# A change to a kernel

A Trainium2 kernel in raw Bass. Each change is traced through the code before it is run; then its result is given, and at the end why.

## The inputs

From the reference program:

~~~python
kernel_name = 'mk_flamingo_gated_d1_seqx_r8_f135c0'
~~~

The reference program's inputs, by name, type and shape:

~~~text
x: float32 [4, 256, 256]
ctx_1024: float32 [4, 256, 128]
g_xattn: float32 [1]
g_ffn: float32 [1]
L0_xattn_in_proj_w: float32 [256, 128]
L0_xattn_conv_w: float32 [256, 4]
L0_xattn_conv_b: float32 [256]
L0_xattn_x_proj_w: float32 [40, 256]
L0_xattn_dt_proj_w: float32 [256, 8]
L0_xattn_dt_proj_b: float32 [256]
L0_xattn_A_log: float32 [256, 16]
L0_xattn_D: float32 [256]
L0_ffn_w_gate: float32 [256, 1024]
L0_ffn_w_up: float32 [256, 1024]
L0_ffn_w_down: float32 [1024, 256]
~~~

## The kernel

This version passes the check below. Parts that the changes do not touch are left out, as marked.

~~~python
from contextlib import ExitStack
import concourse.bass as bass
from concourse import mybir
B, L, D_CTX, D_IN, NS, DR, TAPS, HID = 4, 256, 128, 256, 16, 8, 4, 1024
P = 128
C = D_IN // P
ES = P // NS
GROUPS = D_IN // ES
UNITS = GROUPS // 2
QUADS = 4
SETS = GROUPS // C // QUADS
KB = D_IN // P
IC = HID // (4 * P)
EPS = 1e-5
N_DECAY = 8
N_STATE = 4
N_PROD = 6
WORK = 3
WARM = 40
SPREAD_AHEAD = 4
T, A, V, G, S = "tensor", "scalar", "vector", "gpsimd", "sync"
ALL = (T, A, V, G, S)
FRONT = ("context", "conv", "gate_in", "b_wide", "c_wide", "step_low", "step", "softplus", "delta", "halves")
def order():
    steps = [(ALL, ("load",)), (ALL, ("masks",)), ((T, A), ("context", 0)), (ALL, ("taps",))]
    steps += [((T,), ("conv", 0, q)) for q in range(4)]
    steps += [((T, V), ("project",)), ((A,), ("gate_in", 0)), ((T, A, V), ("step_low", 0)), ((T, A), ("step", 0)),
              (ALL, ("softplus", 0)), ((A,), ("project",)), ((A,), ("tables",)), ((T, A), ("b_wide", 0)),
              (ALL, ("delta", 0)), ((A, V), ("halves", 0, 0)), ((A, V), ("halves", 0, 1)), ((T, A), ("c_wide", 0)),
              (ALL, ("ahead",)), ((V, G), ("context", 0)), (ALL, ("context", 1))]
    front = {n: [] for n in range(B * UNITS)}
    behind = {n: [] for n in range(B * UNITS)}
    def put(n, engines, *step):
        (front if step[0] in FRONT else behind)[n].append((engines, step))
    for b in range(B):
        first = UNITS * b
        n = first - UNITS
        if b >= 2:
            put(n - 5, ALL, "context", b)
        if b >= 1:
            for q in range(4):
                put(n + q + (1 if b == 1 else -2), (T,), "conv", b, q)
            late = b == 1
            put(n + 3 + late, (A,), "gate_in", b)
            put(n + 5 + late, (T, V), "step_low", b)
            put(n + 6 + late, (T,), "step", b)
            put(n + 6 + late, (A,), "softplus", b)
            put(n + 7 + late, (V, G), "softplus", b)
            put(n + 7 + late, (G,), "delta", b)
            put(n + 8, (T,), "b_wide", b)
            put(n + 9, (A,), "b_wide", b)
            put(n + 10, (A, V), "halves", b, 0)
            put(n + 11, (A, V, S), "halves", b, 1)
            put(n + 10, (T,), "c_wide", b)
            put(n + 11, (A,), "c_wide", b)
        if b == 0:
            put(12, (A,), "silu", -1)
            for i in range(4):
                put((1, 3, 13, 14)[i], (A, V, G), "split_up", i)
        n = first + UNITS
        put(first + 11, (V, G), "finish", b, 0)
# ... lines 62 to 93 left out
    last = B - 1
    before = last - 1
# ... lines 96 to 111 left out
def banks(steps):
    used, at = [[] for _ in range(WORK + 4)], {}
    for engines, s in steps:
        kind = s[0]
        if T not in engines:
            continue
        if kind in ("b_wide", "c_wide", "step_low") and s[1] == 0:
            keys, bank = [s], 0 if kind == "b_wide" else 1
        elif kind in ("context", "b_wide", "c_wide", "step_low", "step") or (kind == "conv" and s[2] == 0):
            keys, bank = [s[:2] if kind == "conv" else s], 2
        elif kind == "project":
            keys, bank = [("project", i) for i in range(3)], 0
        elif kind in ("residual", "normed"):
            keys, bank = [s], 0
        elif kind in ("gate", "up"):
# ... lines 127 to 142 left out
def group(k, half):
    within = k % (UNITS // C)
    quad = 2 * (within % 2) + half
    return quad * SETS + within // 2, quad
def gated_block(nc, x, ctx_in, g_mix, g_ffn, in_w, conv_w, conv_b, xproj_w, step_w, step_b, a_log, skip,
                w_gate, w_up, w_down, out):
    F32, BF16, F32R = mybir.dt.float32, mybir.dt.bfloat16, mybir.dt.float32r
    ALU, ACT = mybir.AluOpType, mybir.ActivationFunctionType
    STEPS = order()
    BANK = banks(STEPS)
    with ExitStack() as stack:
        def sb(name, shape, dt=F32):
            return stack.enter_context(nc.sbuf_tensor(name, shape, dt))
        def sem(name):
            return stack.enter_context(nc.semaphore(name))
# ... lines 158 to 168 left out
        up_raw = sb("up_raw", [P, KB, 2, HID])
        down_sb = sb("down_sb", [P, IC, 4, D_IN])
        ident = sb("ident", [P, P])
        plus_b = sb("plus_b", [P, P], BF16)
        minus_b = sb("minus_b", [P, P], BF16)
        spread_r = sb("spread_r", [P, ES, P], F32R)
        warm = sb("warm", [P, P], BF16)
        gather = sb("gather", [P, SETS, 32])
        power = sb("power", [P, C])
        in_taps = sb("in_taps", [P, TAPS, D_IN])
        xproj_t = sb("xproj_t", [P, C, DR + 2 * NS])
        b_wide = sb("b_wide", [P, C, P])
        c_wide = sb("c_wide", [P, C, P])
        step_wt = sb("step_wt", [DR, D_IN])
        a_exp = sb("a_exp", [P, GROUPS])
        a_neg = sb("a_neg", [P, GROUPS])
        gains = sb("gains", [P, 2])
        up_hi = sb("up_hi", [P, KB, 2, 4, D_IN], F32R)
        up_lo = sb("up_lo", [P, KB, 2, 4, D_IN], F32R)
        ctx_t = sb("ctx_t", [P, 2, TAPS - 1 + L])
        stats = sb("stats", [P, B, C, 6])
        moments = sb("moments", [P, B, C, 2])
        veps = sb("veps", [P, B, C])
        rstd = sb("rstd", [P, B, C])
        shift = sb("shift", [P, B, C])
        z_gate = sb("z_gate", [P, 2, C, L])
        u = sb("u", [P, 2, C, L])
        bc = sb("bc", [P, 2, 2, L])
        low = sb("low", [DR, 2, L])
        sp_abs = sb("sp_abs", [P, C, L])
        sp_exp = sb("sp_exp", [P, C, L])
        sp_pos = sb("sp_pos", [P, C, L])
        sp_ln = sb("sp_ln", [P, C, L])
        sp_back = sb("sp_back", [P, C, L])
        sp_lost = sb("sp_lost", [P, C, L])
        du_parts = sb("du_parts", [P, 2, C, L], F32R)
        delta = sb("delta", [P, C, L])
# ... lines 206 to 228 left out
        dec_ps = [stack.enter_context(nc.psum_tensor(f"dec_ps{i}", [P, 2, L], F32)) for i in range(2)]
        drv_ps = [stack.enter_context(nc.psum_tensor(f"drv_ps{i}", [P, 2, L], F32)) for i in range(2)]
        y_ps = stack.enter_context(nc.psum_tensor("y_ps", [P, C, L], F32))
        work = [stack.enter_context(nc.psum_tensor(f"work{i}", [P, 2, L], F32)) for i in range(WORK)]
# ... lines 233 to 238 left out
        warm_ready, blank, masks_ready, pads_ready = sem("warm_ready"), sem("blank"), sem("masks_ready"), sem("pads_ready")
        masks_cast, diags_ready, taps_ready = sem("masks_cast"), sem("diags_ready"), sem("taps_ready")
        project_ready, a_raw, a_ready, gains_ready = sem("project_ready"), sem("a_raw"), sem("a_ready"), sem("gains_ready")
        hi_ready, lo_ready = sem("hi_ready"), sem("lo_ready")
        filled = [sem(f"filled{i}") for i in range(WORK + 4)]
        ctx_turned = sem("ctx_turned")
        x_stats, x_moments, x_veps, x_rstd, x_shift = (sem(n) for n in ("x_stats", "x_moments", "x_veps", "x_rstd", "x_shift"))
        u_ready, z_ready, b_ready, c_ready, low_ready = (sem(n) for n in ("u_ready", "z_ready", "b_ready", "c_ready", "low_ready"))
        abs_ready, pos_ready, exp_ready, ln_ready = (sem(n) for n in ("abs_ready", "pos_ready", "exp_ready", "ln_ready"))
        back_ready, lost_ready, sum_ready, delta_ready, du_ready = (
            sem(n) for n in ("back_ready", "lost_ready", "sum_ready", "delta_ready", "du_ready"))
        delta_hi, delta_lo, du_hi, du_lo = (sem(n) for n in ("delta_hi", "delta_lo", "du_hi", "du_lo"))
        du_moved = sem("du_moved")
        zero_col = sem("zero_col")
        delta_spread, du_spread, decay_ready, drive_ready, scanned, prod_ready, summed = (
            sem(n) for n in ("delta_spread", "du_spread", "decay_ready", "drive_ready", "scanned", "prod_ready", "summed"))
# ... lines 255 to 261 left out
        def steps_of(engine):
            return [step for engines, step in STEPS if engine in engines]
        def has(eng, key):
            n, before, _ = BANK[key]
            eng.wait_ge(filled[n], before + 1)
            return work[n]
        def last_read(key):
            kind, b = key[0], key[1]
            if kind == "wins":
                return kept_ready, 8 * b + 4 * key[2] + 2 * key[3] + 2
            return {
                "taps": lambda: (taps_ready, b + 1), "project": lambda: (project_ready, b + 1),
                "context": lambda: (ctx_turned, b + 1), "conv": lambda: (u_ready, b + 1),
                "b_wide": lambda: (b_ready, b + 1), "c_wide": lambda: (c_ready, b + 1), "step_low": lambda: (low_ready, b + 1),
                "step": lambda: (pos_ready, b + 1), "residual": lambda: (x2_ready, C * (b + 1)),
                "normed": lambda: (xnt_lo_ready, b + 1), "gate": lambda: (gate_ready if b == B - 1 else gate_out, 4 * b + key[2] + 1),
                "up": lambda: (h_ready, 4 * b + key[2] + 1), "down": lambda: (result_ready, C * (b + 1) if len(key) == 2 else C * b + key[2] + 1),
            }[kind]()
        def direct(b, which):
            return which == 0 or b == 0
        def index(b, k):
            return UNITS * b + k
        @block.sync
        def _(sp):
# ... lines 286 to 289 left out
            sp.dma_start(step_w_sb[:], step_w.rearrange("(c p) r -> p c r", p=P)).then_inc(proj_loaded, 16)
            sp.dma_start(a_log_sb[:], a_log.rearrange("(g e) n -> g (e n)", e=ES)).then_inc(proj_loaded, 16)
            for dst, src in ((conv_b_sb, conv_b), (step_b_sb, step_b), (skip_sb, skip)):
                sp.dma_start(dst[:], src.rearrange("(c p) -> p c", p=P), allow_slow_non_contiguous=True).then_inc(small_loaded, 16)
            sp.dma_start(gains_sb[:, 0:1], g_mix[None, :].broadcast_to([P, 1])).then_inc(small_loaded, 16)
            sp.dma_start(gains_sb[:, 1:2], g_ffn[None, :].broadcast_to([P, 1])).then_inc(small_loaded, 16)
            sp.dma_start(x_sb[:, 0], x[0].rearrange("(c p) d -> p c d", p=P)).then_inc(x_loaded[0], 16)
            for b in range(1, B):
                sp.dma_start(ctx_sb[:, b], ctx_in[b].rearrange("(c p) d -> p c d", p=P)).then_inc(ctx_loaded[b], 16)
                sp.dma_start(x_sb[:, b], x[b].rearrange("(c p) d -> p c d", p=P)).then_inc(x_loaded[b], 16)
            sp.dma_start(up_raw[:, :, 0], w_gate.rearrange("(k p) i -> p k i", p=P)).then_inc(up_loaded, 16)
            sp.dma_start(up_raw[:, :, 1], w_up.rearrange("(k p) i -> p k i", p=P)).then_inc(up_loaded, 16)
            sp.dma_start(down_sb[:], w_down.rearrange("(c p j) n -> p c j n", p=P, j=4)).then_inc(down_loaded, 16)
            for step in steps_of(S):
                if step[0] == "halves":
                    b = step[1]
                    if b >= 2:
                        sp.wait_ge(du_spread, UNITS * (b - 1))
                    for part, ready in ((0, du_hi), (1, du_lo)):
                        sp.wait_ge(ready, b + 2)
# ... lines 310 to 321 left out
            for b in range(B):
                sp.wait_ge(stored[b], 16 if b < B - 1 else 32)
        @block.gpsimd
        def _(pool):
            for step in steps_of(G):
                kind, b = step[0], step[1] if len(step) > 1 else None
                if kind == "masks":
                    pool.memset(warm[:], 0.0).then_inc(warm_ready, 1)
                    pool.memset(ident[:], 0.0).then_inc(blank, 1)
                    pool.memset(ctx_t[:, :, 0:TAPS - 1], 0.0).then_inc(pads_ready, 1)
                    pool.memset(spread_f[:], 0.0).then_inc(blank, 1)
                    pool.memset(gather[:], 1.0).then_inc(blank, 1)
                    pool.memset(power[:], -0.5).then_inc(pads_ready, 1)
                    pool.memset(decay[:, :, :, 0:1], 0.0).then_inc(zero_col, 1)
                    pool.wait_ge(blank, 3)
                    pool.affine_select(out=ident[:], in_=ident[:], compare_op=ALU.not_equal, fill=1.0, base=0,
                                       pattern=[[-1, P]], channel_multiplier=1).then_inc(masks_ready, 1)
                    wide = spread_f[:].rearrange("p g (e n) -> p g e n", n=NS)
                    for rows, base in ((0, 0), (1, -64)):
                        pool.affine_select(out=wide, in_=wide, compare_op=ALU.not_equal, fill=1.0, base=base,
                                           pattern=[[-ES, ES], [-1, ES], [0, NS]],
                                           channel_multiplier=1).then_inc(masks_ready, 1)
                        pool.wait_ge(masks_ready, 2 + rows)
                    pool.affine_select(out=gather[:], in_=gather[:], compare_op=ALU.is_ge, fill=0.0, base=0,
                                       pattern=[[P, SETS], [-NS, 32]], channel_multiplier=1).then_inc(masks_ready, 1)
                    pool.wait_ge(masks_ready, 4)
                    pool.affine_select(out=gather[:], in_=gather[:], compare_op=ALU.is_ge, fill=0.0, base=NS - 1,
                                       pattern=[[-P, SETS], [NS, 32]], channel_multiplier=-1).then_inc(masks_ready, 1)
                elif kind == "context":
                    pool.wait_ge(pads_ready, 2)
                    pool.wait_ge(x_veps, b + 1)
                    pool.tensor_tensor(rstd[:, b], veps[:, b], power[:], ALU.pow).then_inc(x_rstd, 1)
                elif kind == "split_up":
                    k, w = divmod(step[1], 2)
                    if step[1] % 2:
                        continue
                    pool.wait_ge(hi_ready, step[1] + 1)
                    pool.tensor_tensor(up_lo[:, k, w], up_raw[:, k, w].rearrange("p (g j) -> p j g", j=4),
                                       up_hi[:, k, w].bitcast(F32), ALU.subtract).then_inc(lo_ready, 1)
                elif kind == "softplus":
                    pool.wait_ge(pos_ready, b + 1)
                    pool.wait_ge(lost_ready, b + 1)
                    pool.tensor_tensor(sp_abs[:], sp_pos[:], sp_lost[:], ALU.add).then_inc(sum_ready, 1)
                elif kind == "delta" and b:
# ... lines 366 to 368 left out
                    pool.wait_ge(delta_lo, 2 * b)
                    pool.tensor_tensor(delta[:], sp_abs[:], sp_ln[:], ALU.add).then_inc(delta_ready, 1)
                    pool.wait_ge(delta_ready, b + 1)
                    pool.wait_ge(du_hi, b + 1)
                    pool.wait_ge(du_lo, b + 1)
                    pool.tensor_tensor(du[:], delta[:], u[:, b % 2], ALU.mult).then_inc(du_ready, 1)
                elif kind == "unit":
                    n = index(*step[1:])
                    pool.wait_ge(scanned, n + 1)
                    pool.wait_ge(c_ready, b + 1)
                    if n >= N_PROD:
                        pool.wait_ge(summed, (n - N_PROD) // 2 + 1)
                    pool.tensor_tensor(prod[:, n % N_PROD], state[:, n % N_STATE],
                                       bc[:, b % 2, 1:2].broadcast_to([P, 2, L]), ALU.mult).then_inc(prod_ready, 1)
                elif kind == "finish":
                    n = C * b + step[2]
                    pool.wait_ge(skip_added, n + 1)
                    pool.wait_ge(z_ready, b + 1)
                    pool.tensor_tensor(mixed[:, step[2]], mixed[:, step[2]], z_gate[:, b % 2, step[2]],
                                       ALU.mult).then_inc(mixed_ready, 1)
# ... lines 389 to 392 left out
        def _(act):
            def decay_of(n):
# ... lines 395 to 398 left out
                if n >= N_DECAY:
                    act.wait_ge(scanned, n - N_DECAY + 1)
                for half in range(2):
                    g, _ = group(k, half)
# ... lines 403 to 405 left out
                last.then_inc(decay_ready, 1)
            for step in steps_of(A):
                kind, b = step[0], step[1] if len(step) > 1 else None
                if kind == "load":
                    act.preload_act_table_set("silu_and_others")
                elif kind == "masks":
                    act.wait_ge(masks_ready, 5)
                    act.activation(spread_r[:], spread_f[:], ACT.Copy).then_inc(masks_cast, 1)
                    act.activation(plus_b[:], ident[:], ACT.Copy).then_inc(masks_cast, 1)
                    act.activation(minus_b[:], ident[:], ACT.Copy, scale=-1.0).then_inc(masks_cast, 1)
                elif kind == "taps":
                    for i in range(2):
                        bank = has(act, ("taps", i))
                        act.activation(in_taps[:, 2 * i:2 * i + 2, :], bank[:], ACT.Copy).then_inc(taps_ready, 1)
                elif kind == "project":
                    act.wait_ge(project_ready, 2)
                    bank = has(act, ("project", 2))
                    act.activation(a_exp[:], bank[:, 0, 0:GROUPS], ACT.Copy).then_inc(project_ready, 1)
                elif kind == "context":
                    bank = has(act, step)
# ... lines 426 to 429 left out
                    act.activation(ctx_t[:, b % 2, TAPS - 1:], bank[:].rearrange("p a t -> p (a t)")[:, 0:L],
                                   ACT.Copy).then_inc(ctx_turned, 1)
                elif kind == "gate_in":
                    act.preload_act_table_set("silu_and_others")
# ... lines 434 to 437 left out
                    if b >= 2:
                        act.wait_ge(mixed_ready, C * (b - 1))
                    for c in range(C):
                        last = act.activation(u[:, b % 2, c], bank[:, c], ACT.Silu, bias=conv_b_sb[:, c:c + 1])
                    last.then_inc(u_ready, 1)
                    act.preload_act_table_set("natural_log_exp_and_others")
                elif kind in ("b_wide", "c_wide"):
                    bank = has(act, step)
                    i = 0 if kind == "b_wide" else 1
                    if b >= 2:
                        act.wait_ge((scanned, prod_ready)[i], UNITS * (b - 1))
                    act.activation(bc[:, b % 2, i], bank[:, 0], ACT.Copy).then_inc((b_ready, c_ready)[i], 1)
                elif kind == "softplus":
                    bank = has(act, ("step", b))
                    if b:
                        act.wait_ge(exp_ready, b)
                        act.wait_ge(lost_ready, b)
                        act.wait_ge(sum_ready, b)
# ... lines 456 to 466 left out
                elif kind == "halves":
                    src, ready, done = ((delta, delta_ready, delta_hi), (du, du_ready, du_hi))[step[2]]
                    act.wait_ge(ready, b + 1)
                    if direct(*step[1:]):
                        if b >= 2:
                            act.wait_ge(delta_spread, UNITS * (b - 1))
                        for q in range(2):
                            rows = slice(64 * q, 64 * q + 64)
                            act.activation((delta_h, du_h)[step[2]][rows, b % 2, q], src[rows], ACT.Copy).then_inc(done, 1)
                    else:
                        if b >= 2:
# ... lines 478 to 514 left out
                elif kind == "silu":
                    act.preload_act_table_set("silu_and_others")
                    for z in {-1: (0, 1), B - 2: ()}.get(b, (b + 2,)):
# ... lines 518 to 520 left out
                        for c in range(C):
                            last = act.activation(z_gate[:, z % 2, c], x_sb[:, z, c], ACT.Silu,
                                                  bias=shift[:, z, c:c + 1], scale=rstd[:, z, c:c + 1])
                        last.then_inc(z_ready, 1)
                    for i in range(4 if b >= 0 else 0):
                        act.wait_ge(gate_out, 4 * b + i + 1)
# ... lines 527 to 536 left out
        def _(dve):
            for step in steps_of(V):
                kind, b = step[0], step[1] if len(step) > 1 else None
                if kind == "taps":
                    dve.wait_ge(taps_loaded, 32)
                    dve.wait_ge(masks_ready, 1)
                    for c in range(C):
                        for k in range(TAPS):
                            last = dve.tensor_scalar(taps_d[:, c, k], ident[:], conv_w_sb[:, c, k:k + 1], None, ALU.mult)
                        last.then_inc(diags_ready, 1)
                elif kind == "project":
                    bank = has(dve, ("project", 0))
                    W = DR + 2 * NS
                    src = bank[:, :, 0:W]
                    dve.tensor_copy(xproj_t[:], src)
                    dve.tensor_copy(b_wide[:].rearrange("p c (e n) -> p c e n", n=NS),
                                    src[:, :, None, DR:DR + NS].broadcast_to([P, C, ES, NS]))
                    dve.tensor_copy(c_wide[:].rearrange("p c (e n) -> p c e n", n=NS),
                                    src[:, :, None, DR + NS:W].broadcast_to([P, C, ES, NS])).then_inc(project_ready, 1)
                    bank = has(dve, ("project", 1))
                    dve.tensor_copy(step_wt[:], bank[0:DR].rearrange("p a t -> p (a t)")[:, 0:D_IN]).then_inc(project_ready, 1)
                elif kind == "context":
                    dve.wait_ge(x_loaded[b], 16)
                    for c in range(C):
                        dve.bn_stats(stats[:, b, c], x_sb[:, b, c]).then_inc(x_stats, 1)
                    for c in range(C):
                        dve.wait_ge(x_stats, C * b + c + 1)
                        dve.bn_aggr(moments[:, b, c], stats[:, b, c]).then_inc(x_moments, 1)
                    dve.wait_ge(x_moments, C * (b + 1))
                    dve.tensor_scalar(veps[:, b], moments[:, b, :, 1], EPS, None, ALU.add).then_inc(x_veps, 1)
                    dve.wait_ge(x_rstd, b + 1)
                    dve.scalar_tensor_tensor(shift[:, b], moments[:, b, :, 0], -1.0, rstd[:, b], ALU.mult,
                                             ALU.mult).then_inc(x_shift, 1)
                elif kind == "step_low":
                    bank = has(dve, step)
                    dve.tensor_copy(low[:, b % 2], bank[0:DR, 0]).then_inc(low_ready, 1)
                elif kind == "split_up" and step[1] % 2:
                    k, w = divmod(step[1], 2)
                    dve.wait_ge(hi_ready, step[1] + 1)
                    dve.tensor_tensor(up_lo[:, k, w], up_raw[:, k, w].rearrange("p (g j) -> p j g", j=4),
                                      up_hi[:, k, w].bitcast(F32), ALU.subtract).then_inc(lo_ready, 1)
                elif kind == "softplus":
                    dve.wait_ge(exp_ready, b + 1)
                    dve.tensor_scalar(sp_back[:], sp_exp[:], 1.0, 1.0, ALU.add, ALU.subtract).then_inc(back_ready, 1)
                    dve.wait_ge(back_ready, b + 1)
                    if b:
                        dve.wait_ge(sum_ready, b)
                    dve.tensor_tensor(sp_lost[:], sp_exp[:], sp_back[:], ALU.subtract).then_inc(lost_ready, 1)
                elif kind == "delta" and b == 0:
                    dve.wait_ge(ln_ready, b + 1)
                    dve.wait_ge(sum_ready, b + 1)
                    dve.tensor_tensor(delta[:], sp_abs[:], sp_ln[:], ALU.add).then_inc(delta_ready, 1)
                    dve.wait_ge(delta_ready, 1)
                    dve.tensor_tensor(du[:], delta[:], u[:, 0], ALU.mult).then_inc(du_ready, 1)
                elif kind == "halves":
                    src, hi, done = ((delta, delta_hi, delta_lo), (du, du_hi, du_lo))[step[2]]
                    if direct(*step[1:]):
                        dst = (delta_h, du_h)[step[2]]
                        for q in range(2):
                            dve.wait_ge(hi, 2 * b + q + 1)
                            rows, other = slice(64 * q, 64 * q + 64), slice(64 - 64 * q, 128 - 64 * q)
                            dve.tensor_tensor(dst[other, b % 2, q], src[rows], dst[rows, b % 2, q].bitcast(F32),
                                              ALU.subtract).then_inc(done, 1)
                    else:
                        dve.wait_ge(hi, b + 2)
                        dve.tensor_tensor(du_parts[:, 1], src[:], du_parts[:, 0].bitcast(F32), ALU.subtract).then_inc(done, 1)
                elif kind == "unit":
                    n = index(*step[1:])
                    dve.wait_ge(du_spread, n + 1)
                    dve.wait_ge(b_ready, b + 1)
                    drive = drv_ps[n % 2]
                    dve.tensor_tensor(drive[:], drive[:], bc[:, b % 2, 0:1].broadcast_to([P, 2, L]),
                                      ALU.mult).then_inc(drive_ready, 1)
                    dve.wait_ge(drive_ready, n + 1)
                    dve.wait_ge(decay_ready, n + 1)
                    if n >= N_STATE:
                        dve.wait_ge(prod_ready, n - N_STATE + 1)
                    dve.tensor_tensor_scan(state[:, n % N_STATE].rearrange("p a t -> p (a t)"),
                                           decay[:, n % N_DECAY].rearrange("p a t -> p (a t)"),
                                           drive[:].rearrange("p a t -> p (a t)"), 0.0, ALU.mult,
                                           ALU.add).then_inc(scanned, 1)
                elif kind == "finish":
                    c = step[2]
                    n = C * b + c
                    dve.wait_ge(summed, UNITS // 2 // C * (n + 1))
                    dve.wait_ge(u_ready, b + 1)
                    if b:
                        has(dve, ("residual", b - 1))
# ... lines 625 to 694 left out
        def _(pe):
            def take(key):
                n, _, prior = BANK[key]
                if prior:
                    pe.wait_ge(*last_read(prior))
                return work[n]
            def spread(n, src, dst, ready):
                b, k = divmod(n, UNITS)
                c = k // (UNITS // C)
                for half in range(2):
                    g, quad = group(k, half)
                    last = pe.matmul(dst[n % 2][:, half], spread_r[:, g % ES], src[:, b % 2, quad // 2, c],
                                     start=True, stop=True)
                last.then_inc(ready, 1)
            def spread_delta(n):
                if n % UNITS == 0:
                    pe.wait_ge(delta_hi, 2 * (n // UNITS + 1))
                    pe.wait_ge(delta_lo, 2 * (n // UNITS + 1))
                if n >= 2:
                    pe.wait_ge(decay_ready, n - 1)
                spread(n, delta_h, dec_ps, delta_spread)
            def spread_du(n):
                if n % UNITS == 0:
                    if n == 0:
                        pe.wait_ge(du_hi, 2)
                        pe.wait_ge(du_lo, 2)
                    else:
                        pe.wait_ge(du_moved, 64 * (n // UNITS))
                if n >= 2:
                    pe.wait_ge(scanned, n - 1)
                spread(n, du_h, drv_ps, du_spread)
            def sum_states(s):
                b, r = divmod(s, UNITS // 2)
                c, r = divmod(r, SETS)
                pe.wait_ge(prod_ready, 2 * s + 2)
                if r == 0 and s >= SETS:
                    pe.wait_ge(skip_added, C * b + c)
                for quad in range(QUADS):
                    n = 2 * s + quad // 2
                    last = pe.matmul(y_ps[32 * quad:32 * quad + 32, c], gather[:, r], prod[:, n % N_PROD, quad % 2],
                                     start=(r == 0), stop=(r == SETS - 1), tile_position=(0, 32 * quad))
                last.then_inc(summed, 1)
            for step in steps_of(T):
# ... lines 738 to 751 left out
                elif kind == "project":
                    pe.wait_ge(proj_loaded, 16 * 3)
                    bank = take(("project", 0))
                    W = DR + 2 * NS
# ... lines 756 to 759 left out
                    for c in range(C):
                        last = pe.transpose(bank[0:DR, 0, c * P:(c + 1) * P], step_w_sb[:, c], ident[:])
                    last.then_inc(filled[BANK["project", 1][0]], 1)
                    bank = take(("project", 2))
                    pe.transpose(bank[:, 0, 0:GROUPS], a_log_sb[:], ident[0:GROUPS, 0:GROUPS]).then_inc(
                        filled[BANK["project", 2][0]], 1)
                elif kind == "context":
                    pe.wait_ge(ctx_loaded[b], 16)
                    if b == 0:
                        pe.wait_ge(masks_ready, 1)
                    bank = take(step)
                    for c in range(C):
                        last = pe.transpose(bank[:, 0, c * P:(c + 1) * P], ctx_sb[:, b, c], ident[:])
                    last.then_inc(filled[2], 1)
                elif kind == "conv":
                    q = step[2]
# ... lines 776 to 782 left out
                    bank = work[BANK["conv", b][0]]
                    for k in range(2 * (q % 2), 2 * (q % 2) + 2):
                        last = pe.matmul(bank[:, c], in_taps[:, k, c * P:(c + 1) * P], ctx_t[:, b % 2, k:k + L],
                                         start=(k == 0), stop=(k == TAPS - 1))
                    if q == 3:
                        last.then_inc(filled[BANK["conv", b][0]], 1)
                elif kind in ("b_wide", "c_wide"):
                    pe.wait_ge(u_ready, b + 1)
                    bank = take(step)
                    for c in range(C):
                        last = pe.matmul(bank[:, 0], (b_wide if kind == "b_wide" else c_wide)[:, c], u[:, b % 2, c],
                                         start=(c == 0), stop=(c == C - 1))
                    last.then_inc(filled[BANK[step][0]], 1)
                elif kind == "step_low":
                    pe.wait_ge(u_ready, b + 1)
                    if b == 0:
                        pe.wait_ge(project_ready, 2)
                    bank = take(step)
                    for c in range(C):
                        last = pe.matmul(bank[0:DR, 0], xproj_t[:, c, 0:DR], u[:, b % 2, c], start=(c == 0), stop=(c == C - 1))
                    last.then_inc(filled[BANK[step][0]], 1)
                elif kind == "step":
                    pe.wait_ge(low_ready, b + 1)
                    bank = take(step)
                    for c in range(C):
                        last = pe.matmul(bank[:, c], step_wt[:, c * P:(c + 1) * P], low[:, b % 2], start=True, stop=True)
                    last.then_inc(filled[2], 1)
                elif kind == "ahead":
                    pe.wait_ge(masks_cast, 3)
                    for n in range(SPREAD_AHEAD):
                        spread_delta(n)
                        if n == 1:
                            spread_du(0)
                elif kind == "unit":
                    n = index(*step[1:])
# ... lines 818 to 826 left out
                elif kind == "residual":
                    pe.wait_ge(mixed_ready, C * (b + 1))
                    bank = take(step)
                    for lt in range(C):
                        for c in range(C):
                            last = pe.transpose(bank[:, lt, c * P:(c + 1) * P], mixed[:, c, lt * P:(lt + 1) * P], ident[:])
                    last.then_inc(filled[BANK[step][0]], 1)
                elif kind == "normed":
                    pe.wait_ge(xn_ready, C * (b + 1))
# ... lines 836 to 882 left out
_INS = ['x', 'ctx_1024', 'g_xattn', 'g_ffn', 'L0_xattn_in_proj_w', 'L0_xattn_conv_w', 'L0_xattn_conv_b',
        'L0_xattn_x_proj_w', 'L0_xattn_dt_proj_w', 'L0_xattn_dt_proj_b', 'L0_xattn_A_log', 'L0_xattn_D',
        'L0_ffn_w_gate', 'L0_ffn_w_up', 'L0_ffn_w_down']
def kernel(**inputs):
# ... lines 887 to 891 left out
    for name in _INS:
        a = _np.ascontiguousarray(inputs[name])
        arrays[f"in_{name}_dram"] = a
        args.append(nc.dram_tensor(f"in_{name}_dram", a.shape, mybir.dt.from_np(a.dtype), kind="ExternalInput").ap())
    args.append(nc.dram_tensor("out_dram", (B, L, D_IN), mybir.dt.float32, kind="ExternalOutput").ap())
# ... lines 897 to 900 left out
~~~

## The check

Each version is built for the chip and then run in the instruction-level simulator with its race detector on. The run must end, and the outputs must be finite and agree with the reference within bounds. A version can fail by a data race, a semaphore race, a deadlock, NaN or inf, wrong values, a read of memory that it has not written, or a refusal by the build. The simulator fills memory that was never written with NaN and refuses most reads of bytes that still belong to an earlier tile. The race detector takes semaphore waits and drains, with what follows from them, as order. Queue order serves between TensorE's matmuls and transposes, except in the row-tile case below; on another engine it does not order a compute instruction's write after an earlier compute instruction's read, whatever the distance. It also counts as data races, when nothing orders them, two engines on one PSUM bank and 32-partition quadrant, reads included; two matmuls from different row tiles of one tiling mode into one bank and quadrant; and two Pool instructions in which different Q7 cores both read or both write the same 16 partitions, the cores being counted from each operand's start partition. A wait on an engine's compute instruction covers its earlier compute instructions. Most reads of SBUF or PSUM bytes last written under another tensor's name are refused, padding included.

## Change 1, to the kernel above

~~~diff
--- before.py
+++ after.py
@@ -20,14 +20,13 @@
 SPREAD_AHEAD = 4
 T, A, V, G, S = "tensor", "scalar", "vector", "gpsimd", "sync"
 ALL = (T, A, V, G, S)
-FRONT = ("context", "conv", "gate_in", "b_wide", "c_wide", "step_low", "step", "softplus", "delta", "halves")
+FRONT = ("context", "conv", "gate_in", "x_dbl", "step", "bc", "softplus", "delta", "halves")
 def order():
-    steps = [(ALL, ("load",)), (ALL, ("masks",)), ((T, A), ("context", 0)), (ALL, ("taps",))]
+    steps = [((T, A), ("load",)), ((G,), ("masks",)), ((T, A), ("context", 0)), (ALL, ("taps",)), ((A,), ("masks",))]
     steps += [((T,), ("conv", 0, q)) for q in range(4)]
-    steps += [((T, V), ("project",)), ((A,), ("gate_in", 0)), ((T, A, V), ("step_low", 0)), ((T, A), ("step", 0)),
-              (ALL, ("softplus", 0)), ((A,), ("project",)), ((A,), ("tables",)), ((T, A), ("b_wide", 0)),
-              (ALL, ("delta", 0)), ((A, V), ("halves", 0, 0)), ((A, V), ("halves", 0, 1)), ((T, A), ("c_wide", 0)),
-              (ALL, ("ahead",)), ((V, G), ("context", 0)), (ALL, ("context", 1))]
+    steps += [((T, V), ("project",)), ((A,), ("gate_in", 0)), ((T, A, V), ("x_dbl", 0)), ((T, A), ("step", 0)),
+              (ALL, ("softplus", 0)), ((T, A), ("bc", 0)), (ALL, ("delta", 0)), ((A, V), ("halves", 0, 0)),
+              ((A,), ("project",)), ((A,), ("tables",)), ((A, V), ("halves", 0, 1)), (ALL, ("ahead",))]
     front = {n: [] for n in range(B * UNITS)}
     behind = {n: [] for n in range(B * UNITS)}
     def put(n, engines, *step):
@@ -42,17 +41,18 @@
                 put(n + q + (1 if b == 1 else -2), (T,), "conv", b, q)
             late = b == 1
             put(n + 3 + late, (A,), "gate_in", b)
-            put(n + 5 + late, (T, V), "step_low", b)
+            put(n + 5 + late, (T, A, V), "x_dbl", b)
             put(n + 6 + late, (T,), "step", b)
             put(n + 6 + late, (A,), "softplus", b)
             put(n + 7 + late, (V, G), "softplus", b)
             put(n + 7 + late, (G,), "delta", b)
-            put(n + 8, (T,), "b_wide", b)
-            put(n + 9, (A,), "b_wide", b)
             put(n + 10, (A, V), "halves", b, 0)
+            put(n + 10, (T,), "bc", b)
             put(n + 11, (A, V, S), "halves", b, 1)
-            put(n + 10, (T,), "c_wide", b)
-            put(n + 11, (A,), "c_wide", b)
+            put(n + 11, (A,), "bc", b)
+        if b < 2:
+            put(0, (T, A), "context", 1) if b == 0 else None
+            put(3 + b, (V, G), "context", b)
         if b == 0:
             put(12, (A,), "silu", -1)
             for i in range(4):
@@ -115,9 +115,9 @@
         kind = s[0]
         if T not in engines:
             continue
-        if kind in ("b_wide", "c_wide", "step_low") and s[1] == 0:
-            keys, bank = [s], 0 if kind == "b_wide" else 1
-        elif kind in ("context", "b_wide", "c_wide", "step_low", "step") or (kind == "conv" and s[2] == 0):
+        if kind in ("x_dbl", "bc") and s[1] == 0:
+            keys, bank = [s], 0 if kind == "bc" else 1
+        elif kind in ("context", "x_dbl", "step", "bc") or (kind == "conv" and s[2] == 0):
             keys, bank = [s[:2] if kind == "conv" else s], 2
         elif kind == "project":
             keys, bank = [("project", i) for i in range(3)], 0
@@ -172,13 +172,13 @@
         plus_b = sb("plus_b", [P, P], BF16)
         minus_b = sb("minus_b", [P, P], BF16)
         spread_r = sb("spread_r", [P, ES, P], F32R)
+        spread_bc_f = sb("spread_bc_f", [4 * NS, 2, P])
+        spread_bc = sb("spread_bc", [4 * NS, 2, P], F32R)
         warm = sb("warm", [P, P], BF16)
         gather = sb("gather", [P, SETS, 32])
         power = sb("power", [P, C])
         in_taps = sb("in_taps", [P, TAPS, D_IN])
         xproj_t = sb("xproj_t", [P, C, DR + 2 * NS])
-        b_wide = sb("b_wide", [P, C, P])
-        c_wide = sb("c_wide", [P, C, P])
         step_wt = sb("step_wt", [DR, D_IN])
         a_exp = sb("a_exp", [P, GROUPS])
         a_neg = sb("a_neg", [P, GROUPS])
@@ -193,6 +193,7 @@
         shift = sb("shift", [P, B, C])
         z_gate = sb("z_gate", [P, 2, C, L])
         u = sb("u", [P, 2, C, L])
+        bc_parts = sb("bc_parts", [4 * NS, L], F32R)
         bc = sb("bc", [P, 2, 2, L])
         low = sb("low", [DR, 2, L])
         sp_abs = sb("sp_abs", [P, C, L])
@@ -243,7 +244,8 @@
         filled = [sem(f"filled{i}") for i in range(WORK + 4)]
         ctx_turned = sem("ctx_turned")
         x_stats, x_moments, x_veps, x_rstd, x_shift = (sem(n) for n in ("x_stats", "x_moments", "x_veps", "x_rstd", "x_shift"))
-        u_ready, z_ready, b_ready, c_ready, low_ready = (sem(n) for n in ("u_ready", "z_ready", "b_ready", "c_ready", "low_ready"))
+        u_ready, z_ready, bc_hi, bc_lo, bc_ready, low_ready = (
+            sem(n) for n in ("u_ready", "z_ready", "bc_hi", "bc_lo", "bc_ready", "low_ready"))
         abs_ready, pos_ready, exp_ready, ln_ready = (sem(n) for n in ("abs_ready", "pos_ready", "exp_ready", "ln_ready"))
         back_ready, lost_ready, sum_ready, delta_ready, du_ready = (
             sem(n) for n in ("back_ready", "lost_ready", "sum_ready", "delta_ready", "du_ready"))
@@ -272,7 +274,7 @@
             return {
                 "taps": lambda: (taps_ready, b + 1), "project": lambda: (project_ready, b + 1),
                 "context": lambda: (ctx_turned, b + 1), "conv": lambda: (u_ready, b + 1),
-                "b_wide": lambda: (b_ready, b + 1), "c_wide": lambda: (c_ready, b + 1), "step_low": lambda: (low_ready, b + 1),
+                "bc": lambda: (bc_ready, b + 1), "x_dbl": lambda: (bc_lo, b + 1),
                 "step": lambda: (pos_ready, b + 1), "residual": lambda: (x2_ready, C * (b + 1)),
                 "normed": lambda: (xnt_lo_ready, b + 1), "gate": lambda: (gate_ready if b == B - 1 else gate_out, 4 * b + key[2] + 1),
                 "up": lambda: (h_ready, 4 * b + key[2] + 1), "down": lambda: (result_ready, C * (b + 1) if len(key) == 2 else C * b + key[2] + 1),
@@ -330,10 +332,11 @@
                     pool.memset(ident[:], 0.0).then_inc(blank, 1)
                     pool.memset(ctx_t[:, :, 0:TAPS - 1], 0.0).then_inc(pads_ready, 1)
                     pool.memset(spread_f[:], 0.0).then_inc(blank, 1)
+                    pool.memset(spread_bc_f[:], 0.0).then_inc(blank, 1)
                     pool.memset(gather[:], 1.0).then_inc(blank, 1)
                     pool.memset(power[:], -0.5).then_inc(pads_ready, 1)
                     pool.memset(decay[:, :, :, 0:1], 0.0).then_inc(zero_col, 1)
-                    pool.wait_ge(blank, 3)
+                    pool.wait_ge(blank, 4)
                     pool.affine_select(out=ident[:], in_=ident[:], compare_op=ALU.not_equal, fill=1.0, base=0,
                                        pattern=[[-1, P]], channel_multiplier=1).then_inc(masks_ready, 1)
                     wide = spread_f[:].rearrange("p g (e n) -> p g e n", n=NS)
@@ -342,9 +345,15 @@
                                            pattern=[[-ES, ES], [-1, ES], [0, NS]],
                                            channel_multiplier=1).then_inc(masks_ready, 1)
                         pool.wait_ge(masks_ready, 2 + rows)
+                    wide = spread_bc_f[:].rearrange("p i (e n) -> p i e n", n=NS)
+                    for rows, base in ((0, 0), (1, -2 * NS)):
+                        pool.affine_select(out=wide, in_=wide, compare_op=ALU.not_equal, fill=1.0, base=base,
+                                           pattern=[[-NS, 2], [0, ES], [-1, NS]],
+                                           channel_multiplier=1).then_inc(masks_ready, 1)
+                        pool.wait_ge(masks_ready, 4 + rows)
                     pool.affine_select(out=gather[:], in_=gather[:], compare_op=ALU.is_ge, fill=0.0, base=0,
                                        pattern=[[P, SETS], [-NS, 32]], channel_multiplier=1).then_inc(masks_ready, 1)
-                    pool.wait_ge(masks_ready, 4)
+                    pool.wait_ge(masks_ready, 6)
                     pool.affine_select(out=gather[:], in_=gather[:], compare_op=ALU.is_ge, fill=0.0, base=NS - 1,
                                        pattern=[[-P, SETS], [NS, 32]], channel_multiplier=-1).then_inc(masks_ready, 1)
                 elif kind == "context":
@@ -375,7 +384,7 @@
                 elif kind == "unit":
                     n = index(*step[1:])
                     pool.wait_ge(scanned, n + 1)
-                    pool.wait_ge(c_ready, b + 1)
+                    pool.wait_ge(bc_ready, b + 1)
                     if n >= N_PROD:
                         pool.wait_ge(summed, (n - N_PROD) // 2 + 1)
                     pool.tensor_tensor(prod[:, n % N_PROD], state[:, n % N_STATE],
@@ -409,8 +418,9 @@
                 if kind == "load":
                     act.preload_act_table_set("silu_and_others")
                 elif kind == "masks":
-                    act.wait_ge(masks_ready, 5)
+                    act.wait_ge(masks_ready, 7)
                     act.activation(spread_r[:], spread_f[:], ACT.Copy).then_inc(masks_cast, 1)
+                    act.activation(spread_bc[:], spread_bc_f[:], ACT.Copy).then_inc(masks_cast, 1)
                     act.activation(plus_b[:], ident[:], ACT.Copy).then_inc(masks_cast, 1)
                     act.activation(minus_b[:], ident[:], ACT.Copy, scale=-1.0).then_inc(masks_cast, 1)
                 elif kind == "taps":
@@ -441,12 +451,17 @@
                         last = act.activation(u[:, b % 2, c], bank[:, c], ACT.Silu, bias=conv_b_sb[:, c:c + 1])
                     last.then_inc(u_ready, 1)
                     act.preload_act_table_set("natural_log_exp_and_others")
-                elif kind in ("b_wide", "c_wide"):
+                elif kind == "x_dbl":
                     bank = has(act, step)
-                    i = 0 if kind == "b_wide" else 1
+                    if b:
+                        has(act, ("bc", b - 1))
+                    act.activation(bc_parts[0:2 * NS], bank[0:2 * NS, 0], ACT.Copy).then_inc(bc_hi, 1)
+                elif kind == "bc":
+                    bank = has(act, step)
                     if b >= 2:
-                        act.wait_ge((scanned, prod_ready)[i], UNITS * (b - 1))
-                    act.activation(bc[:, b % 2, i], bank[:, 0], ACT.Copy).then_inc((b_ready, c_ready)[i], 1)
+                        act.wait_ge(scanned, UNITS * (b - 1))
+                        act.wait_ge(prod_ready, UNITS * (b - 1))
+                    act.activation(bc[:, b % 2], bank[:], ACT.Copy).then_inc(bc_ready, 1)
                 elif kind == "softplus":
                     bank = has(act, ("step", b))
                     if b:
@@ -547,12 +562,8 @@
                 elif kind == "project":
                     bank = has(dve, ("project", 0))
                     W = DR + 2 * NS
-                    src = bank[:, :, 0:W]
-                    dve.tensor_copy(xproj_t[:], src)
-                    dve.tensor_copy(b_wide[:].rearrange("p c (e n) -> p c e n", n=NS),
-                                    src[:, :, None, DR:DR + NS].broadcast_to([P, C, ES, NS]))
-                    dve.tensor_copy(c_wide[:].rearrange("p c (e n) -> p c e n", n=NS),
-                                    src[:, :, None, DR + NS:W].broadcast_to([P, C, ES, NS])).then_inc(project_ready, 1)
+                    dve.tensor_copy(xproj_t[:, :, 0:2 * NS], bank[:, :, DR:W])
+                    dve.tensor_copy(xproj_t[:, :, 2 * NS:W], bank[:, :, 0:DR]).then_inc(project_ready, 1)
                     bank = has(dve, ("project", 1))
                     dve.tensor_copy(step_wt[:], bank[0:DR].rearrange("p a t -> p (a t)")[:, 0:D_IN]).then_inc(project_ready, 1)
                 elif kind == "context":
@@ -567,14 +578,12 @@
                     dve.wait_ge(x_rstd, b + 1)
                     dve.scalar_tensor_tensor(shift[:, b], moments[:, b, :, 0], -1.0, rstd[:, b], ALU.mult,
                                              ALU.mult).then_inc(x_shift, 1)
-                elif kind == "step_low":
+                elif kind == "x_dbl":
                     bank = has(dve, step)
-                    dve.tensor_copy(low[:, b % 2], bank[0:DR, 0]).then_inc(low_ready, 1)
-                elif kind == "split_up" and step[1] % 2:
-                    k, w = divmod(step[1], 2)
-                    dve.wait_ge(hi_ready, step[1] + 1)
-                    dve.tensor_tensor(up_lo[:, k, w], up_raw[:, k, w].rearrange("p (g j) -> p j g", j=4),
-                                      up_hi[:, k, w].bitcast(F32), ALU.subtract).then_inc(lo_ready, 1)
+                    dve.tensor_copy(low[:, b % 2], bank[2 * NS:2 * NS + DR, 0]).then_inc(low_ready, 1)
+                    dve.wait_ge(bc_hi, b + 1)
+                    dve.tensor_tensor(bc_parts[2 * NS:4 * NS], bank[0:2 * NS, 0], bc_parts[0:2 * NS].bitcast(F32),
+                                      ALU.subtract).then_inc(bc_lo, 1)
                 elif kind == "softplus":
                     dve.wait_ge(exp_ready, b + 1)
                     dve.tensor_scalar(sp_back[:], sp_exp[:], 1.0, 1.0, ALU.add, ALU.subtract).then_inc(back_ready, 1)
@@ -603,7 +612,7 @@
                 elif kind == "unit":
                     n = index(*step[1:])
                     dve.wait_ge(du_spread, n + 1)
-                    dve.wait_ge(b_ready, b + 1)
+                    dve.wait_ge(bc_ready, b + 1)
                     drive = drv_ps[n % 2]
                     dve.tensor_tensor(drive[:], drive[:], bc[:, b % 2, 0:1].broadcast_to([P, 2, L]),
                                       ALU.mult).then_inc(drive_ready, 1)
@@ -786,20 +795,22 @@
                                          start=(k == 0), stop=(k == TAPS - 1))
                     if q == 3:
                         last.then_inc(filled[BANK["conv", b][0]], 1)
-                elif kind in ("b_wide", "c_wide"):
-                    pe.wait_ge(u_ready, b + 1)
-                    bank = take(step)
-                    for c in range(C):
-                        last = pe.matmul(bank[:, 0], (b_wide if kind == "b_wide" else c_wide)[:, c], u[:, b % 2, c],
-                                         start=(c == 0), stop=(c == C - 1))
-                    last.then_inc(filled[BANK[step][0]], 1)
-                elif kind == "step_low":
+                elif kind == "x_dbl":
                     pe.wait_ge(u_ready, b + 1)
                     if b == 0:
                         pe.wait_ge(project_ready, 2)
                     bank = take(step)
                     for c in range(C):
-                        last = pe.matmul(bank[0:DR, 0], xproj_t[:, c, 0:DR], u[:, b % 2, c], start=(c == 0), stop=(c == C - 1))
+                        last = pe.matmul(bank[0:2 * NS + DR, 0], xproj_t[:, c], u[:, b % 2, c], start=(c == 0), stop=(c == C - 1))
+                    last.then_inc(filled[BANK[step][0]], 1)
+                elif kind == "bc":
+                    pe.wait_ge(bc_hi, b + 1)
+                    pe.wait_ge(bc_lo, b + 1)
+                    if b == 0:
+                        pe.wait_ge(masks_cast, 2)
+                    bank = take(step)
+                    for i in range(2):
+                        last = pe.matmul(bank[:, i], spread_bc[:, i], bc_parts[:], start=True, stop=True)
                     last.then_inc(filled[BANK[step][0]], 1)
                 elif kind == "step":
                     pe.wait_ge(low_ready, b + 1)
@@ -808,7 +819,7 @@
                         last = pe.matmul(bank[:, c], step_wt[:, c * P:(c + 1) * P], low[:, b % 2], start=True, stop=True)
                     last.then_inc(filled[2], 1)
                 elif kind == "ahead":
-                    pe.wait_ge(masks_cast, 3)
+                    pe.wait_ge(masks_cast, 4)
                     for n in range(SPREAD_AHEAD):
                         spread_delta(n)
                         if n == 1:
~~~

### Trace

1. Hunks in order.
- `FRONT` and the prologue: `b_wide`, `c_wide` and `step_low` become `x_dbl` and `bc`. The ScalarE `("masks",)` moves after taps. `((A,), ("project",))` moves from before `b_wide 0` to after `("halves", 0, 0)`. Contexts move into units 0, 3 and 4.
- `put` calls: `x_dbl` for T, A, V; `bc` on T at n+10 and on A at n+11.
- `banks`: `bc 0` gets bank 0, `x_dbl 0` bank 1, later ones bank 2.
- SBUF: `b_wide` and `c_wide` go; `spread_bc_f`, `spread_bc` and `bc_parts` come.
- Semaphores: `b_ready` and `c_ready` become `bc_hi`, `bc_lo`, `bc_ready`; `last_read` follows.
- Pool: `blank` 4, two more selects, `masks_ready` up to 7, units wait on `bc_ready`.
- ScalarE: one more cast, `x_dbl` and `bc` branches.
- VectorE: the project copies are reordered, the `x_dbl` branch is new, and the `split_up` branch is gone.
- TensorE: `x_dbl` writes 40 rows, `bc` is new, `masks_cast` 4.

2. Mask counts. Blanks are ident, spread_f, spread_bc_f and gather: 4, matching `wait_ge(blank, 4)`. The selects give ident 1, spread 2 and 3, bc 4 and 5, gather 6 and 7. The waits in between are 2, 3, 4, 5 and 6, each reached by the instruction just before it. ScalarE waits for 7, which arrives. Casts: spread_r 1, spread_bc 2, plus_b 3, minus_b 4; TensorE `bc 0` waits for 2 and `ahead` for 4. These counts agree.

3. Mask values. For base 0 the tested value is p - 16i - n, so row p = 16i+n gets 1 at every e. For base -32 it is row 32+16i+n. The matmul over 64 rows then sums hi and lo of B (i=0) and C (i=1). `xproj_t` now has B and C in columns 0:32 and the step part in 32:40, so `bank[0:32]` is B and C and `bank[32:40]` is the step. The values are right.

4. Does the `x_dbl` bank collide? ScalarE reads partitions 0:32 while VectorE copies 32:40. The Trainium skill's PSUM page says that different quadrants of one bank may be accessed together. VectorE then runs `dve.wait_ge(bc_hi, b + 1)` before reading 0:32. The subtraction takes one PSUM input and one SBUF input and writes 32:64 of `bc_parts`, which is legal. The bank is released on `bc_lo`, which follows both readers.

5. Overwriting `bc_parts` at b=1: ScalarE first runs `has(act, ("bc", 0))`, so the matmuls have read it; VectorE's half follows `bc_hi`. For `bc` at b=2, ScalarE waits for both `scanned` and `prod_ready` at 16 (UNITS is 16), covering both readers of `bc[:, 0]`. At b=3 both waits are for 32. No race in either.

6. SBUF growth: 2 x 128 x 4 = 1 KiB for each spread buffer, 1 KiB for `bc_parts`, less 2 KiB removed. The net is +1 KiB; the total cannot be formed.

7. The moved ScalarE `("project",)`: who depends on its increment? It is the reader of `("project", 2)` and the third increment of `project_ready`; VectorE gives the first two. `banks` puts the three project keys with `bank = 0`, and the new `bc 0` also in bank 0. TensorE's order is project, x_dbl 0, step 0, bc 0. `take(("bc", 0))` waits on `last_read` of the prior occupant. If that is `("project", 2)`, the wait is `project_ready >= 3`.

ScalarE's order is now gate_in 0, x_dbl 0, softplus 0, bc 0, halves 0 0, project. Its `bc 0` starts with `has(act, step)`, which waits for the `filled` increment of TensorE's `bc 0`. TensorE waits for ScalarE's project copy, and that copy sits behind ScalarE's `bc 0`. This is a cycle.

8. Is project 2 really in bank 0? The assignment loop of `banks` is partly left out. Banks 1 and 2 can be ruled out from the passing version: there `step_low 0` (bank 1) and `step 0` (bank 2) were both taken before ScalarE's project, with softplus 0 ahead of it on ScalarE, so either would have locked. Bank 0 fits: the old `b_wide 0` came after ScalarE's project. A bank above 2 is not excluded by the printed lines, but the literal 0 speaks against it.

9. The removed VectorE branch: `elif kind == "split_up" and step[1] % 2`. Steps are 0 to 3. Pool is unchanged: `if step[1] % 2: continue`. Pool therefore handles steps 0 and 2, writing `up_lo[:, 0, 0]` and `up_lo[:, 1, 0]`, each with one `lo_ready`. Steps 1 and 3 used to write `up_lo[:, 0, 1]` and `up_lo[:, 1, 1]` on VectorE. `put(..., (A, V, G), "split_up", i)` still lists V, but no printed branch takes it there. `lo_ready` ends at 2 instead of 4.

The TensorE lines that wait on `lo_ready` are left out. A consumer that counts all four blocks waits for ever; one without such a wait would read unwritten `up_lo`. The `up` matmuls need w=1, so one of the two follows.

10. Remaining places. `("context", 0)` on V and G now comes at unit 3, before silu -1 at unit 12, so `rstd` and `shift` for batches 0 and 1 are ready. `context 1` on T and A sits at unit 0, ahead of `conv 1` at units 1 to 4. The write of `low[:, b % 2]` at b=2 follows `filled` of `x_dbl 2`, which is issued after step 0 on TensorE. None of these fails.

11. Weighing. The bank 0 cycle between TensorE `bc 0` and ScalarE project is met first, in the prologue, on every schedule, given the assignment in step 8. Should that bank differ, the missing `split_up` half leaves `lo_ready` at 2, which most likely hangs the first `up` work and otherwise becomes an unwritten read. Nothing earlier shows a race or an illegal operand. The forecast is a deadlock.

Verdict before the run: it deadlocks (chance of passing: 3 in 100).

### Result

The version deadlocked.

~~~text
DeadlockException: Deadlock detected!
simulate(): machine quiescent with 16 timeline(s) still parked — deadlock:
  Core 0: PE waits for ACT, ACT waits for PE.
  Core 0: PE is stuck at I-1993 (Matmult, kernel.py:813): project_ready (Sem124) is 2 and must be >= 3. ACT I-516 (Activation, kernel.py:433) would add 1, but comes 4 instructions after I-510, where ACT is stuck.
  Core 0: ACT is stuck at I-510 (Activation, k
~~~

## Trying a fix

Step 7 found it. PE's line wants project_ready at 3 and shows 2; ACT's I-516 would add the last count, four instructions behind I-510, where ACT is stuck. The message is cut there. Step 9's missing VectorE `split_up` branch is a separate printed slip, mended too.

~~~diff
--- before.py
+++ after.py
@@ -26,6 +26,6 @@
     steps += [((T,), ("conv", 0, q)) for q in range(4)]
     steps += [((T, V), ("project",)), ((A,), ("gate_in", 0)), ((T, A, V), ("x_dbl", 0)), ((T, A), ("step", 0)),
-              (ALL, ("softplus", 0)), ((T, A), ("bc", 0)), (ALL, ("delta", 0)), ((A, V), ("halves", 0, 0)),
-              ((A,), ("project",)), ((A,), ("tables",)), ((A, V), ("halves", 0, 1)), (ALL, ("ahead",))]
+              (ALL, ("softplus", 0)), ((A,), ("project",)), ((T, A), ("bc", 0)), (ALL, ("delta", 0)),
+              ((A, V), ("halves", 0, 0)), ((A,), ("tables",)), ((A, V), ("halves", 0, 1)), (ALL, ("ahead",))]
     front = {n: [] for n in range(B * UNITS)}
     behind = {n: [] for n in range(B * UNITS)}
@@ -585,4 +585,9 @@
                     dve.tensor_tensor(bc_parts[2 * NS:4 * NS], bank[0:2 * NS, 0], bc_parts[0:2 * NS].bitcast(F32),
                                       ALU.subtract).then_inc(bc_lo, 1)
+                elif kind == "split_up" and step[1] % 2:
+                    k, w = divmod(step[1], 2)
+                    dve.wait_ge(hi_ready, step[1] + 1)
+                    dve.tensor_tensor(up_lo[:, k, w], up_raw[:, k, w].rearrange("p (g j) -> p j g", j=4),
+                                      up_hi[:, k, w].bitcast(F32), ALU.subtract).then_inc(lo_ready, 1)
                 elif kind == "softplus":
                     dve.wait_ge(exp_ready, b + 1)
~~~

ScalarE now gives the third `project_ready` before it waits for `bc 0`, so TensorE can take bank 0; `tables` still follows the copy. VectorE again writes both w=1 blocks and `lo_ready` reaches 4. No buffer or semaphore is added. The remaining risk is in left-out lines that the first hang kept from running, such as the bodies of `tables`, `load` and `conv`. A pass is the likelier outcome. Chance of passing: 83 in 100.

The patched version passed the check.

The pass bears out the ring between `bc 0` and the copy. The `split_up` hunk was not tested alone; neither was run on a chip. The patch cures the fault, giving up only the copy's place behind `halves 0 0`. Moving `bc 0` behind the copy also breaks the ring. The forecast says the hang kept `load` and `conv` from running, but ScalarE's `load` and TensorE's `conv 0` steps come before `bc 0`.

## Why change 1 failed

The rule comes from the code: two in-order queues must not each stand at a wait that only an instruction behind the other's wait can satisfy. In the original kernel `b_wide 0` also used bank 0, but ScalarE ran `("project",)` first, so the wait that guards the bank's handover could be satisfied. A chip would hang too (not run); the Trainium skill's page on debugging hangs lists unsatisfiable semaphore waits as a cause.

The trace in hindsight. The forecast was right. Step 7 decided it. Step 8 rested on the left-out part of `banks`; its exclusion of banks 1 and 2 holds against the old prologue, and the message settles the doubt in favour of bank 0. Step 9 found a second slip: with steps 1 and 3 unhandled, two of the four `up_lo` blocks are never written. Its effect depends on left-out TensorE lines and no run shows it; the patched version restores the branch.

To carry over. When a step that frees a PSUM bank is moved later on one engine's queue, check that nothing that engine waits for before the moved step depends, directly or through other engines, on the bank's next user. When a handler branch is deleted, check that the schedule no longer sends its steps to that engine.
